# A change to a kernel

A Trainium2 kernel in raw Bass. Each change is traced through the code before it is run; then its result is given, and at the end why.

## The inputs

The reference program's inputs, by name, type and shape:

~~~text
x: float32 [16, 128, 256]
ctx_2048: float32 [16, 128, 256]
pos_BxS2: int32 [16, 128]
itok_BxS_4096_4607: int32 [16, 128]
L0_attn_wq: float32 [256, 256]
L0_attn_bq: float32 [256]
L0_attn_wk: float32 [256, 256]
L0_attn_bk: float32 [256]
L0_attn_wv: float32 [256, 256]
L0_attn_bv: float32 [256]
L0_attn_wo: float32 [256, 256]
L0_attn_bo: float32 [256]
L0_xattn_ssm_kernel: float32 [16, 256]
L0_xattn_D: float32 [16]
L0_ffn_gate_w: float32 [8, 256]
L0_ffn_w13: float32 [8, 512, 256]
L0_ffn_w2: float32 [8, 256, 256]
L0_ffn_sw1: float32 [256, 256]
L0_ffn_sw2: float32 [256, 256]
L0_ffn_sw3: float32 [256, 256]
L0_ffn_expert_bias: float32 [8]
L1_attn_Wq: float32 [256, 256]
L1_attn_Wk: float32 [256, 256]
L1_attn_Wv: float32 [256, 256]
L1_attn_Wo: float32 [256, 256]
L1_xattn_Wq: float32 [2048, 256]
L1_xattn_Wk: float32 [512, 256]
L1_xattn_Wv: float32 [512, 256]
L1_xattn_Wo: float32 [256, 2048]
L1_xattn_q_norm_w: float32 [128]
L1_xattn_k_norm_w: float32 [128]
L1_ffn_gate_w: float32 [16, 256]
L1_ffn_expert_gate_up: float32 [16, 352, 256]
L1_ffn_expert_down: float32 [16, 256, 176]
L1_ffn_shared_gate_up: float32 [1408, 256]
L1_ffn_shared_down: float32 [256, 704]
L1_ffn_shared_gate_vec: float32 [1, 256]
~~~

## The kernel

This version passes the check below. Parts that the changes do not touch are left out, as marked.

~~~python
from contextlib import ExitStack
import numpy as np
import concourse.bass as bass
from concourse import mybir
F32 = mybir.dt.float32
BF16 = mybir.dt.bfloat16
I32 = mybir.dt.int32
U32 = mybir.dt.uint32
ALU = mybir.AluOpType
ACT = mybir.ActivationFunctionType
AX = mybir.AxisListType
P = 128
NB = 16
D = 256
KC = D // P
NH = 16
LN_EPS = 1e-5
class Chain:
    def __init__(self, eng, sem, per, first=0):
        self.eng, self.sem, self.per, self.first = eng, sem, per, first
    def start(self, rnd):
        self.base, self.n = self.first + rnd * self.per, 0
    def link(self, ins):
        self.n += 1
        ins.then_inc(self.sem, 1)
        self.eng.wait_ge(self.sem, self.base + self.n)
    def end(self):
        assert self.n == self.per, (self.n, self.per)
class Loads:
# ... lines 30 to 39 left out
    def fetch(self, eng):
        for k, src in self.sources.items():
            eng.dma_start(self.tiles[k][:], src).then_inc(self.sem, 16)
# ... lines 43 to 58 left out
def rounds(eng, front, back):
    front(0)
    front(1)
    back(0)
    with eng.Fori(2, NB) as b:
# ... lines 64 to 78 stand in the diff
    with eng.Fori(1, n) as i:
        body(i)
def stage_semaphores(nc, ctx, prefix):
    made = []
# ... lines 83 to 90 left out
def count(value):
    return max(value, 0) if isinstance(value, int) else value
def bcast(ap, n):
    return ap.unsqueeze(2).to_broadcast([ap.shape[0], ap.shape[1], n])
def layer_norm_stats(nc, link, r, stats, mv, ve, fence):
    link(nc.vector.bn_stats(stats[:, :], r))
    nc.vector.sem_inc(fence, 1)
    link(nc.vector.bn_aggr(mv[:, :], stats[:, :]))
    return nc.vector.tensor_scalar(ve[:, :], mv[:, 1:2], LN_EPS, None, ALU.add)
class ZeroRows:
# ... lines 101 to 104 left out
    def fetch(self, eng):
        for i in range(self.n):
            eng.dma_start(self.dram[i], self.rows).then_inc(self.sem, 16)
class Sorted:
# ... lines 109 to 122 left out
    def mark(self, nc, link, iota, idxf):
# ... lines 124 to 126 left out
        with nc.allow_low_precision(reason="the sums are 0 or 1"):
            link(nc.vector.tensor_reduce(self.mask[:, 4:4 + NB, :], self.oh.rearrange("p k b e -> p b e k"), AX.X, ALU.add))
# ... lines 129 to 137 left out
    def place(self, nc, link, ps_rank, ps_count):
        E, K, cum = self.E, self.K, self.cum
        link(nc.vector.tensor_scalar(self.tiles[:], ps_count, 1.0 / P, (P - 1) / P - (P - 1) / (2 * P), ALU.mult, ALU.add))
        link(nc.vector.tensor_scalar(cum[0][:, 8:8 + E], self.tiles[:], NEAREST, NEAREST, ALU.add, ALU.subtract))
# ... lines 142 to 144 left out
        link(nc.vector.tensor_tensor(self.base[:], self.upto, self.tiles[:], ALU.subtract))
# ... lines 146 to 149 left out
        link(nc.vector.tensor_reduce(self.slot.rearrange("p k b -> p (k b)"), self.slots.rearrange("p k b e -> p (k b) e"), AX.X, ALU.add))
        return nc.vector.tensor_copy(self.slot_u[:], self.slot[:])
    def experts(self, nc, link, number):
# ... lines 153 to 155 left out
        link(nc.vector.tensor_reduce(self.expf[:], self.past[:], AX.X, ALU.add))
# ... lines 157 to 161 left out
def mx_scales(nc, link, v, amax, scale, inv):
    link(nc.vector.tensor_reduce(amax, v, AX.X, ALU.max, apply_absolute_value=True))
# ... lines 164 to 166 left out
def mx_round(nc, link, v, m):
# ... lines 168 to 171 left out
    return nc.vector.tensor_tensor(v, v, m, ALU.subtract)
WG, WROWS, BL = 12, 4, 32
def attention_stage(nc, g, name, w, biases, causal, to_conv, ahead, mxw=None):
    HD = D // NH
    X, ident = g["X"], g["ident"]
    with ExitStack() as ctx:
        sb = lambda n, s, dt=F32: ctx.enter_context(nc.sbuf_tensor(f"{name}_{n}", s, dt))
        sem = stage_semaphores(nc, ctx, name)
# ... lines 180 to 186 stand in the diff
        kM = sb("kM", [P, KC, 2, P])
        vz = [sb(f"vz_{u}", [P, NH, 2 * HD]) for u in range(2)]
        if causal:
            mask = sb("mask", [P, 4, P], BF16)
        prob = sb("prob", [P, NH, P])
        nmax = sb("nmax", [P, 4, 4])
        sums = [sb(f"sums{u}", [P, NH]) for u in range(2)]
        probT = sb("probT", [P, NH, P])
        rec, spread, one = sb("rec", [P, NH]), sb("spread", [P, NH, HD]), sb("one", [P, 1])
        recT = sb("recT", [P, KC, P])
# ... lines 197 to 203 stand in the diff
        ps_xv = ps("ps_xv", [P, 2, D])
        ps_pT = ps("ps_pT", [P, 4, P])
        pT_bank = (ps_pT, ps_qk.rearrange("p i c s -> p (i c) s"))
        ps_o = ps("ps_o", [P, 2, KC, P])
        ps_y = ps_o.rearrange("p a c s -> p a (c s)")
# ... lines 209 to 212 left out
        pT_done, pT_in, pv_done, o_ready = sem("pT_done"), sem("pT_in"), sem("pv_done"), sem("o_ready")
        rec_ready, spread_ready, rT_done, rT_in, y_done, y_read = sem("rec_ready"), sem("spread_ready"), sem("rT_done"), sem("rT_in"), sem("y_done"), sem("y_read")
        ve_ready, rstd_ready, xn_ready, x_out = sem("ve_ready"), sem("rstd_ready"), sem("xn_ready"), sem("x_out")
        nT_done, nT_in, zeros_set = sem("nT_done"), sem("nT_in"), sem("zeros_set")
# ... lines 217 to 222 stand in the diff
            wv = [sb(f"wv{u}", [P, NBL, BL]) for u in range(2)]
            wm, wamax = sb("wm", [P, NBL, BL]), sb("wamax", [P, NBL])
            wscale, winv = ([sb(f"{n}{u}", [P, NBL]) for u in range(2)] for n in ("wscale", "winv"))
            wv_in = [sem(f"wv_in{u}") for u in range(2)]
            winv_ready, wscaled, wrounded, wq_ready, dmx = (
                sem("winv_ready"), sem("wscaled"), sem("wrounded"), sem("wq_ready"), sem("dve_mx"))
        with nc.Block() as block:
            @block.sync
            def _(sp):
                def row(b):
                    sp.wait_ge(xT_done, b)
                    sp.dma_start(xs[:], X[:, b, :]).then_inc(xs_in, 16)
                def weights(i, u):
                    if not isinstance(i, int):
# ... lines 237 to 239 left out
                if mxw:
# ... lines 241 to 245 left out
                    with sp.Fori(1, WG // 2) as j:
# ... lines 247 to 256 left out
            def _(pe):
                pe.wait_ge(w.sem, w.total)
                pe.wait_ge(zeros_set, 1)
                def x_transposed(b):
                    pe.wait_ge(xs_in, 16 * b + 16)
                    pe.wait_ge(v_in, b)
                    for c in range(KC):
                        m = nc.tensor.transpose(ps_xv[:, 0, c * P:(c + 1) * P], xs[:, c * P:(c + 1) * P], ident[:])
# ... lines 265 to 294 left out
                def probs_transposed(b, i):
# ... lines 296 to 298 left out
                    for e in range(4):
                        m = nc.tensor.transpose(pT_bank[i % 2][:, e, :], prob[:, 4 * GROUPS[i] + e, :], ident[:])
                    m.then_inc(pT_done, 1)
                def values(b, u, c):
# ... lines 303 to 311 stand in the diff
                            h = 8 * c + 2 * t + e
                            m = nc.tensor.matmul(ps_o[32 * t:32 * t + 32, 0, c, :], vz[u][:, h, :], probT[:, h, :],
                                                 start=e == 0, stop=e == 1)
                    if c == KC - 1:
                        m.then_inc(pv_done, 1)
                def sums_transposed(b):
                    pe.wait_ge(spread_ready, b + 1)
                    for c in range(KC):
                        m = nc.tensor.transpose(ps_o[:, 1, c, :], spread[:, 8 * c:8 * c + 8, :].rearrange("p h d -> p (h d)"), ident[:])
# ... lines 321 to 334 stand in the diff
                        scores(k)
                    if has(1):
                        x_transposed(k + 1)
# ... lines 338 to 345 stand in the diff
                        values(k - 1, 1 - u, 0)
                    if has(1):
                        project(k + 1)
# ... lines 349 to 352 left out
                        project_values(k + 1)
                    if has(-1):
                        output(k - 1)
# ... lines 356 to 362 stand in the diff
                if biases:
                    act.wait_ge(zeros_set, 1)
                def x_in(b):
# ... lines 366 to 368 left out
                def queries(b):
                    act.wait_ge(qk_done, b + 1)
                    act.wait_ge(s_done, b)
                    for c in range(KC):
                        if biases:
                            m = nc.scalar.activation(qT[:, c, :], ps_qk[:, 0, c, :], ACT.Identity, bias=bqs[:, c:c + 1],
# ... lines 375 to 393 left out
                def sums_in(b):
                    act.wait_ge(rT_done, b + 1)
                    act.wait_ge(o_ready, b)
                    nc.scalar.copy(recT[:], ps_o[:, 1]).then_inc(rT_in, 1)
                def result_in(b):
                    act.wait_ge(nT_done, b + 1)
                    nc.scalar.copy(g["QT"][:, :, :, b], ps_o[:, 1]).then_inc(nT_in, 1)
                def period(k, u, has):
                    if has(1):
                        x_in(k + 1)
# ... lines 404 to 411 stand in the diff
                    if has(0):
                        exps(k, u, 0)
                        exps(k, u, 1)
# ... lines 415 to 417 left out
                        sums_in(k - 1)
                    if has(0):
                        exps(k, u, 2)
# ... lines 421 to 427 stand in the diff
                if causal:
# ... lines 429 to 439 stand in the diff
                    dve.wait_ge(s_done, b)
                    for c in range(KC):
                        for e in range(2):
                            if biases:
# ... lines 444 to 449 left out
                def values_in(b, u):
# ... lines 451 to 456 left out
                    if biases:
# ... lines 458 to 461 left out
                def row_max(b):
                    dve.wait_ge(s_done, b + 1)
                    for i in range(2):
                        nc.vector.tensor_reduce(nmax[:, 2 * i:2 * i + 2], ps_s[:, 2 * i:2 * i + 2], AX.X, ALU.max,
# ... lines 466 to 469 left out
                    nc.vector.reciprocal(rec[:], sums[u][:]).then_inc(rec_ready, 1)
                def divide(b):
                    dve.wait_ge(pv_done, b + 1)
# ... lines 473 to 492 stand in the diff
                    dve.wait_ge(x_out, b + 1)
                    cb.end()
                if mxw:
                    cw = Chain(dve, dmx, 6)
# ... lines 497 to 500 left out
                def weights_rounded(i, u):
                    dve.wait_ge(wscaled, i + 1)
                    mx_round(nc, cw.link, wv[u][:], wm[:]).then_inc(wrounded, 1)
# ... lines 504 to 510 stand in the diff
                        row_max(k)
                    if quantise:
                        weight_scales(k - 2, u)
                    if has(1):
                        keys(k + 1)
                    if has(-1):
                        divide(k - 1)
                    if has(1):
                        values_in(k + 1, 1 - u)
# ... lines 520 to 529 stand in the diff
                    pool.wait_ge(rec_ready, b + 1)
                    pool.wait_ge(rT_done, b)
                    nc.gpsimd.tensor_tensor(spread[:], bcast(rec[:, :], HD), one[:, :].unsqueeze(2).to_broadcast([P, NH, HD]),
                                            ALU.mult).then_inc(spread_ready, 1)
                def weights_scaled(i, u):
                    pool.wait_ge(winv_ready, i + 1)
                    nc.gpsimd.tensor_tensor(wv[u][:], wv[u][:], bcast(winv[u][:, :], BL), ALU.mult).then_inc(wscaled, 1)
                def weights_out(i, u):
                    pool.wait_ge(wrounded, i + 1)
# ... lines 539 to 545 stand in the diff
                        weights_scaled(k - 2, u)
                        weights_out(k - 2, u)
# ... lines 548 to 554 stand in the diff
    X, ident, QT = g["X"], g["ident"], g["QT"]
    with ExitStack() as ctx:
        sb = lambda n, s, dt=F32: ctx.enter_context(nc.sbuf_tensor(f"conv_{n}", s, dt))
        sem = stage_semaphores(nc, ctx, "conv")
# ... lines 559 to 564 left out
        os_, res, mv, ve, rstd = ([sb(f"{n}{u}", shape) for u in range(2)] for n, shape in (
            ("os", [P, KC, P]), ("res", [P, D]), ("mv", [P, 2]), ("ve", [P, 1]), ("rstd", [P, 1])))
# ... lines 567 to 570 left out
        kv_ready, y_done, y_read, out_ready = sem("kv_ready"), sem("y_done"), sem("y_read"), sem("out_ready")
# ... lines 572 to 574 left out
        with nc.Block() as block:
            @block.gpsimd
            def _(pool):
# ... lines 578 to 588 left out
                def row(b, u):
                    pool.wait_ge(ve_ready, b + 1)
                    pool.wait_ge(x_out, count(b - 1))
                    nc.gpsimd.tensor_tensor(rstd[u][:, 0:1], ve[u][:, 0:1], g["mhalf"][:, 0:1], ALU.pow).then_inc(rstd_ready, 1)
                rounds2(pool, row, nothing)
            @block.tensor
            def _(pe):
                def head_pair(k):
                    h = 2 * k
                    for u in range(2):
# ... lines 599 to 601 left out
                        pe.wait_ge(y_read, count(2 * (h + u) - 2))
# ... lines 603 to 609 left out
                pe.wait_ge(y_read, 2 * H)
                def row(b, u):
                    pe.wait_ge(os_in, b + 1)
                    pe.wait_ge(res_in, count(b - 1))
                    for c in range(KC):
                        m = nc.tensor.transpose(yT[u][:, c * P:(c + 1) * P], os_[u][:, c, :], ident[:])
# ... lines 616 to 632 left out
            def _(dve):
                dve.wait_ge(w.sem, w.total)
                cr = Chain(dve, chain, 2)
# ... lines 636 to 640 left out
                def head_pair(k, ahead=True):
                    for u in range(2):
                        h = 2 * k + u
                        dve.wait_ge(y_done, h + 1)
                        for c in range(KC):
                            q = QT[:, c, bass.ds(h * I, I), :].unsqueeze(2).to_broadcast([P, I, I, NB])
                            dve.wait_ge(out_ready, count(2 * h + c - 1))
                            nc.vector.tensor_tensor(prod[c][:], y[u][:, c], q, ALU.mult).then_inc(y_read, 1)
                        if ahead:
                            diagonal(h + 2, u)
                        for c in range(KC):
                            dve.wait_ge(y_read, 2 * h + c + 1)
                            nc.vector.tensor_reduce(outT[:, c, bass.ds(h * I, I), :], prod[c].rearrange("p i j b -> p j b i"),
                                                    AX.X, ALU.add).then_inc(out_ready, 1)
# ... lines 655 to 658 left out
                def front(b, u):
                    cr.start(b)
                    dve.wait_ge(oT_done, b + 1)
                    nc.vector.tensor_tensor(res[u][:], yT[u], X[:, b, :], ALU.add).then_inc(res_in, 1)
                    dve.wait_ge(res_in, b + 1)
                    dve.wait_ge(rstd_ready, count(b - 1))
                    layer_norm_stats(nc, cr.link, res[u][:], stats, mv[u], ve[u], fence).then_inc(ve_ready, 1)
                    cr.end()
                def back(b, u):
                    dve.wait_ge(rstd_ready, b + 1)
                    nc.vector.tensor_scalar(X[:, b, :], res[u][:], mv[u][:, 0:1], rstd[u][:, 0:1], ALU.subtract,
# ... lines 670 to 675 left out
def prepare_stage(nc, g, q, w13q, w2q, pos_dram, cos_t, sin_t, ahead):
    E = 8
    HF, N = RHD // 2, NB * 2
    with ExitStack() as ctx:
        sb = lambda n, s, dt=F32: ctx.enter_context(nc.sbuf_tensor(f"pr_{n}", s, dt))
# ... lines 681 to 686 left out
        with nc.Block() as block:
# ... lines 688 to 709 left out
            def _(dve):
                dve.wait_ge(loaded, 32)
                ch = Chain(dve, steps, 2 + 2 * 6 + 1)
# ... lines 713 to 715 left out
                for i, (quarter, shift) in enumerate(((0.0, 0.0), (0.25, np.pi / 2))):
                    ch.link(nc.vector.tensor_scalar(turns[:], ang[:], 1 / (2 * np.pi), quarter, ALU.mult, ALU.add))
                    ch.link(nc.vector.tensor_scalar(turns[:], turns[:], NEAREST, NEAREST, ALU.add, ALU.subtract))
# ... lines 719 to 728 left out
            def _(act):
                def pair(k):
                    for u in range(2):
                        i = 2 * k + u
                        act.wait_ge(t_done, i + 1)
                        if isinstance(k, int) and k >= E // 2:
# ... lines 735 to 747 left out
def mx_limits(nc, link, v, amax, least, most):
    link(nc.vector.tensor_reduce(amax, v, AX.X, ALU.max, apply_absolute_value=True))
# ... lines 750 to 759 left out
def sparse_mx_stage(nc, g, w, w13q, w2q, zeroed, xbuf, ybuf, ahead):
# ... lines 761 to 765 left out
    X, ident, ident_b = g["X"], g["ident"], g["ident_b"]
    with ExitStack() as ctx:
        sb = lambda n, s, dt=F32: ctx.enter_context(nc.sbuf_tensor(f"mx_{n}", s, dt))
        bank = [ctx.enter_context(nc.psum_tensor(f"mx_bank{i}", [P, 512], F32)) for i in (0, 1, 4, 5, 6, 7)]
# ... lines 770 to 791 left out
        stats, mv, ve, rstd = sb("stats", [P, 6]), sb("mv", [P, NB, 2]), sb("ve", [P, NB]), sb("rstd", [P, NB])
# ... lines 793 to 800 left out
        ps_y = [bank[2 + u].rearrange("p (t d) -> p t d", t=2) for u in range(2)]
# ... lines 802 to 813 left out
        sums, ve_ready, rstd_ready, x_out, dback, fence = (
            sem("sums"), sem("ve_ready"), sem("rstd_ready"), sem("x_out"), sem("dve_back"), sem("fence"))
        blocks = lambda a: a.rearrange("p t (n k) -> p (t n) k", k=MXBL)
        def groups(period, eng, lead, lag):
            def peeled(k):
                period(k // 2, k % 2, lambda i: 0 <= k + i < G)
            for k in range(-lead, 4):
                peeled(k)
            with eng.Fori(2, G // 2 - 1) as j:
                for u in range(2):
                    period(j, u, lambda i: True)
            for k in range(G - 2, G + lag):
                peeled(k)
        with nc.Block() as block:
            @block.sync
            def _(sp):
# ... lines 830 to 832 left out
                def period(j, u, has):
                    k = 2 * j + u
                    if has(0):
                        if not isinstance(k, int) or k >= 2:
# ... lines 837 to 842 left out
                groups(period, sp, 0, 2)
            @block.tensor
            def _(pe):
                pe.wait_ge(w.sem, w.total)
                def rows_transposed(i):
                    pe.wait_ge(qT_in, count(i - 1))
                    for r in range(QROWS):
                        for c in range(KC):
                            m = nc.tensor.transpose(ps_r[i % 2][:, r, c, :], X[:, QROWS * i + r, c * P:(c + 1) * P], ident[:])
# ... lines 852 to 863 left out
                def shared_transposed(r):
                    pe.wait_ge(sh_ready, r + 1)
                    for c in range(F // P):
                        m = nc.tensor.transpose(ps_t[:, c, :], sh[r % 2][:, c * P:(c + 1) * P], ident[:])
# ... lines 868 to 908 left out
                def group_down(k, e):
                    pe.wait_ge(qh_in, k + 1)
                    for t in range(T):
                        if t % 2 == 0:
                            pe.wait_ge(y_in, count(2 * (k - 1) + t // 2 + 1))
                        for c in range(F // P):
                            m = nc.tensor.matmul(ps_y[t // 2][:, t % 2, :], hqT[k % 2][:, t, c, :],
# ... lines 916 to 945 left out
            def _(act):
# ... lines 947 to 959 left out
                def weighted(i):
                    act.wait_ge(topn_ready, 1)
                    act.wait_ge(xq_ready, count(i - 1))
                    for r in range(QROWS):
                        b = QROWS * i + r
                        for k in range(K):
                            m = nc.scalar.activation(xv[i % 2][:, r, k, :], X[:, b, :], ACT.Copy, scale=topn[:, k, b:b + 1])
                    m.then_inc(xv_ready, 1)
                def period(j, u, has):
# ... lines 969 to 980 left out
                    if has(-1):
# ... lines 982 to 985 left out
                        for i in range(2):
# ... lines 987 to 989 left out
                            nc.scalar.copy(ysb[1 - u][:, 2 * i:2 * i + 2, :], ps_y[i]).then_inc(y_in, 1)
# ... lines 991 to 997 left out
                groups(period, act, 1, 1)
# ... lines 999 to 1004 left out
            def _(dve):
                ch = Chain(dve, steps, 11 + order.links())
# ... lines 1007 to 1022 left out
                ch.link(nc.vector.tensor_reduce(top.rearrange("p k b -> p (k b)"), order.slots.rearrange("p k b e -> p (k b) e"), AX.X, ALU.add))
# ... lines 1024 to 1031 left out
                cx = Chain(dve, dx, 8)
                def quantise(i):
# ... lines 1034 to 1040 left out
                    cx.link(nc.vector.tensor_tensor(v, v, m, ALU.subtract))
# ... lines 1042 to 1047 left out
                def accumulate(r):
                    dve.wait_ge(sy_done, r + 1)
                    nc.vector.tensor_tensor(acc[:, r, :], ps_sy, X[:, r, :], ALU.add).then_inc(acc_ready, 1)
                ch_ = Chain(dve, dh, 4)
                cc = Chain(dve, dc, 1)
                def period(j, u, has):
# ... lines 1054 to 1073 left out
                cb = Chain(dve, dback, 2 * NB)
                def combine(b):
# ... lines 1076 to 1080 left out
                    layer_norm_stats(nc, cb.link, acc[:, b, :], stats, mv[:, b, :], ve[:, b:b + 1], fence).then_inc(ve_ready, 1)
                def normalise(b):
                    dve.wait_ge(rstd_ready, b + 1)
                    nc.vector.tensor_scalar(X[:, b, :], acc[:, b, :], mv[:, b, 0:1], rstd[:, b:b + 1], ALU.subtract,
                                            ALU.mult).then_inc(x_out, 1)
                for i in range(NPAIR):
                    shared_hidden(i)
                    quantise(i)
# ... lines 1089 to 1092 left out
                groups(period, dve, 0, 1)
                cb.start(0)
# ... lines 1095 to 1109 left out
                cb.end()
                dve.wait_ge(x_out, NB)
            @block.gpsimd
            def _(pool):
# ... lines 1114 to 1121 left out
                def period(j, u, has):
                    k = 2 * j + u
                    if has(0):
# ... lines 1125 to 1127 left out
                        nc.gpsimd.tensor_tensor(hv[u][:], hv[u][:], hm[u][:], ALU.subtract).then_inc(hr_ready, 1)
                groups(period, pool, 0, 0)
# ... lines 1130 to 1139 left out
                for b in range(NB):
                    pool.wait_ge(ve_ready, b + 1)
                    nc.gpsimd.tensor_tensor(rstd[:, b:b + 1], ve[:, b:b + 1], g["mhalf"][:, 0:1], ALU.pow).then_inc(rstd_ready, 1)
# ... lines 1143 to 1146 left out
def rounds2(eng, front, back):
# ... lines 1148 to 1150 left out
    with eng.Fori(1, NB // 2) as k:
# ... lines 1152 to 1156 left out
def woven(eng, slot, n=8):
# ... lines 1158 to 1161 left out
    with eng.Fori(0, NB // 2 - 1) as k:
# ... lines 1163 to 1165 left out
def cross_stage(nc, g, w, ctx_rows, cos_t, sin_t, ahead):
    H, KH, HD, HF = 16, 4, RHD, RHD // 2
    REP, NG, NT, NP_ = H // KH, KH, 2, H // 2
    EPS, SCALE = 1e-6, float(np.float32(1.0) / np.sqrt(np.float32(HD)))
    X, ident = g["X"], g["ident"]
    with ExitStack() as ctx:
        sb = lambda n, s, dt=F32: ctx.enter_context(nc.sbuf_tensor(f"x_{n}", s, dt))
        ps = lambda n, s, dt=F32: ctx.enter_context(nc.psum_tensor(f"x_{n}", s, dt))
# ... lines 1174 to 1190 left out
        res = sb("res", [P, D])
        stats, mv, ve, rstd = sb("stats", [P, 6]), sb("mv", [P, 2]), sb("ve", [P, 1]), sb("rstd", [P, 1])
# ... lines 1193 to 1195 left out
        ps_y = ps_p.rearrange("p t e s -> p (t e s)")[:, 0:D]
        ps_o = ps("o", [P, REP, P])
        QBANK = (2, 3, 0, 1)
        sem = stage_semaphores(nc, ctx, "x")
        S = {n: sem(n) for n in (
            "xs_in", "cT_in", "xT_done", "xT_in", "k_done", "v_done", "v_in", "q_done", "ksq_ready", "qsq_ready",
            "k_parts", "k_mean", "q_parts", "k_ready", "kT_done", "kT_in", "q_ready", "qT_done", "qT_in", "q_mean", "rq_ready", "rs_ready",
            "tabs_ready", "s_done", "nb_ready", "exp_ready", "p_ready", "pT_done", "pT_in", "pv_done", "oT_in", "y_done", "y_read",
            "ve_ready", "rstd_ready", "x_out", "fence", "max_ready", "dve_back", "pool_front", "ns_ready", "rsum_ready")}
        with nc.Block() as block:
            @block.sync
            def _(sp):
                def row(b):
                    sp.wait_ge(S["xT_done"], b)
                    sp.dma_start(xs[:], X[:, b, :]).then_inc(S["xs_in"], 16)
                    sp.wait_ge(S["v_done"], 2 * b)
                    sp.dma_start(cT[:], ctx_rows[b] if isinstance(b, int) else
# ... lines 1213 to 1217 left out
            def _(pe):
# ... lines 1219 to 1224 left out
                def keys_transposed(b, i):
                    pe.wait_ge(S["k_ready"], NT * b + i + 1)
                    for h in range(KH):
                        m = nc.tensor.transpose(F[i][:, h, :], kr[i][:, h, :], ident[:])
# ... lines 1229 to 1231 left out
                def queries_transposed(b, j):
                    pe.wait_ge(S["q_ready"], NG * b + j + 1)
                    for h in range(REP):
                        m = nc.tensor.transpose(F[QBANK[j]][:, h, :], qr[:, j, h, :], ident[:])
                    m.then_inc(S["qT_done"], 1)
                def front(b, u, i):
                    if i == 0:
                        pe.wait_ge(S["xs_in"], 16 * b + 16)
                        pe.wait_ge(S["qT_in"], NG * b)
                        for c in range(KC):
                            m = nc.tensor.transpose(F[0][:, c, :], xs[:, c * P:(c + 1) * P], ident[:])
# ... lines 1243 to 1270 left out
                def probs_transposed(b, i):
                    pe.wait_ge(S["p_ready"], NP_ * b + i + 1)
                    pe.wait_ge(S["pT_in"], NP_ * b + i)
                    if i == 0:
                        pe.wait_ge(S["y_read"], b)
                    for e in range(2):
                        for kt in range(NT):
                            m = nc.tensor.transpose(ps_p[:, kt, e, :], prob[i % 2][:, e, kt * P:(kt + 1) * P], ident[:])
                    m.then_inc(S["pT_done"], 1)
                def values(b, u, j):
                    pe.wait_ge(S["pT_in"], NP_ * b + 2 * j + 2)
                    pe.wait_ge(S["oT_in"], NG * b + j)
                    for kt in range(NT):
                        m = nc.tensor.matmul(ps_o.rearrange("p r d -> p (r d)"), v[u][:, kt, j * HD:(j + 1) * HD],
                                             pT[j % 2][:, kt].rearrange("p r s -> p (r s)"), start=kt == 0, stop=kt == NT - 1)
                    m.then_inc(S["pv_done"], 1)
                def output(b):
                    for h in range(H):
                        if h % REP == 0:
                            pe.wait_ge(S["oT_in"], NG * b + h // REP + 1)
                        m = nc.tensor.matmul(ps_y, oT[:, h, :], wo[:, h, :], start=h == 0, stop=h == H - 1)
# ... lines 1292 to 1312 left out
            def _(act):
# ... lines 1314 to 1356 left out
                def values_in(b, j):
# ... lines 1358 to 1360 left out
                    nc.scalar.copy(oT[:, REP * j:REP * (j + 1), :], ps_o[:]).then_inc(S["oT_in"], 1)
# ... lines 1362 to 1381 left out
            def _(dve):
# ... lines 1383 to 1385 left out
                cb = Chain(dve, S["dve_back"], 2)
                def own_part(bank, which, own_, ss, sq):
                    nc.vector.tensor_reduce(ss, sq, AX.X, ALU.add)
# ... lines 1389 to 1433 left out
                def row_max(b, u, i):
# ... lines 1435 to 1438 left out
                    nc.vector.tensor_reduce(mx[:, hs], ps_s[i % 2][:], AX.X, ALU.max).then_inc(S["max_ready"], 1)
# ... lines 1440 to 1449 left out
                def take_output(b):
                    dve.wait_ge(S["y_done"], b + 1)
                    nc.vector.tensor_tensor(res[:], ps_y, X[:, b, :], ALU.add).then_inc(S["y_read"], 1)
                def result(b):
                    cb.start(b)
                    dve.wait_ge(S["y_read"], b + 1)
                    layer_norm_stats(nc, cb.link, res[:], stats, mv, ve, S["fence"]).then_inc(S["ve_ready"], 1)
                    cb.end()
                    dve.wait_ge(S["rstd_ready"], b + 1)
                    nc.vector.tensor_scalar(X[:, b, :], res[:], mv[:, 0:1], rstd[:, 0:1], ALU.subtract,
                                            ALU.mult).then_inc(S["x_out"], 1)
                    dve.wait_ge(S["x_out"], b + 1)
                def slot(b, u, i, has):
# ... lines 1463 to 1468 left out
                    if i == 0 and has(-1):
                        result(b - 1)
# ... lines 1471 to 1483 left out
                result(NB - 1)
            @block.gpsimd
            def _(pool):
                cp = Chain(pool, S["pool_front"], NT)
# ... lines 1488 to 1516 left out
                def deviation(b):
                    pool.wait_ge(S["ve_ready"], b + 1)
                    nc.gpsimd.tensor_tensor(rstd[:, 0:1], ve[:, 0:1], g["mhalf"][:, 0:1], ALU.pow).then_inc(S["rstd_ready"], 1)
# ... lines 1520 to 1533 left out
def sparse_moe_stage(nc, g, w_sh, w_ex, zeroed, xbuf, ybuf, out):
# ... lines 1535 to 1539 left out
    X, ident = g["X"], g["ident"]
    with ExitStack() as ctx:
        sb = lambda n, s, dt=F32: ctx.enter_context(nc.sbuf_tensor(f"m_{n}", s, dt))
        bank = [ctx.enter_context(nc.psum_tensor(f"m_bank{i}", [P, 512], F32)) for i in range(8)]
# ... lines 1544 to 1556 left out
        stats, mv, ve, rstd = sb("stats", [P, 2, 6]), sb("mv", [P, NB, 2]), sb("ve", [P, NB]), sb("rstd", [P, NB])
# ... lines 1558 to 1564 left out
        ps_y = [bank[6 + u][:, 0:D] for u in range(2)]
# ... lines 1566 to 1573 left out
        hT_done, hT_in, y_done, y_read = sem("hT_done"), sem("hT_in"), sem("y_done"), sem("y_read")
        got_in = [sem(f"got_in{i}") for i in range(DEPTH)]
        sums = [sem(f"sums{u}") for u in range(2)]
        ve_ready, rstd_ready, x_out, dback, fence, stored = (
            sem("ve_ready"), sem("rstd_ready"), sem("x_out"), sem("dve_back"), sem("fence"), sem("stored"))
        def tile_periods(eng, period, lead, lag):
            def peeled(k):
                period(k // 2, k % 2, lambda i: 0 <= k + i < TILES)
            lo, hi = 4, (TILES - 4) // 2
            for k in range(-lead, lo):
                peeled(k)
            with eng.Fori(lo // 2, hi) as j:
                for u in range(2):
                    period(j, u, lambda i: True)
            for k in range(2 * hi, TILES + lag):
                peeled(k)
        with nc.Block() as block:
            @block.sync
            def _(sp):
                w_ex.fetch(sp)
                sp.wait_ge(scattered, 16 * RK * NB)
                def load(j, u, has):
                    k = 2 * j + u
                    if has(0):
                        if not isinstance(k, int) or k >= 2:
                            sp.wait_ge(xT_done, k - 1)
                        sp.dma_start(xs[u][:], xbuf[bass.ds(k * P, P), :]).then_inc(xs_in[u], 16)
                    if has(-4):
                        sp.wait_ge(y_read, k - 3)
                        sp.dma_start(ybuf[bass.ds((k - 4) * P, P), :], ysb[u][:]).then_inc(y_stored[u], 16)
                tile_periods(sp, load, 0, 4)
                for b in range(NB):
                    sp.wait_ge(x_out, b + 1)
                    sp.dma_start(out[b], X[:, b, :]).then_inc(stored, 16)
                sp.wait_ge(stored, 16 * NB)
            @block.tensor
            def _(pe):
                pe.wait_ge(w_sh.sem, w_sh.total)
                def rows_transposed(i):
                    pe.wait_ge(qT_in, count(i - 1))
                    for r in range(QROWS):
                        for c in range(KC):
                            m = nc.tensor.transpose(ps_q[i % 2][:, r, c, :], X[:, QROWS * i + r, c * P:(c + 1) * P], ident[:])
# ... lines 1617 to 1631 left out
                def shared_transposed(r, u):
                    pe.wait_ge(hs_ready, SE * r + (3 if u == 0 else SE))
                    pe.wait_ge(sT_in, count(2 * (r - 1) + u + 1))
                    for i in range(4 * u, min(4 * u + 4, NCH)):
                        n = LASTK if i == NCH - 1 else P
                        m = nc.tensor.transpose(ps_t[u][0:n, i % 4, :], hs[r % 2][:, i * P:i * P + n], ident[:])
                    m.then_inc(sT_done, 1)
                def shared_down(r, u):
# ... lines 1640 to 1642 left out
                    for i in range(4 * u, min(4 * u + 4, NCH)):
                        n = LASTK if i == NCH - 1 else P
                        m = nc.tensor.matmul(ps_y[0], hTs[0:n, i, :], wsd[0:n, i, :], start=i == 0, stop=i == NCH - 1)
# ... lines 1646 to 1658 left out
                def tokens_transposed(k):
# ... lines 1660 to 1662 left out
                    for c in range(KC):
                        m = nc.tensor.transpose(ps_x[u][:, c, :], xs[u][:, c * P:(c + 1) * P], ident[:])
                    m.then_inc(xT_done, 1)
                def hidden_transposed(k):
# ... lines 1667 to 1669 left out
                    for i in range(2):
                        m = nc.tensor.transpose(ps_t[u][0:FH, i, :], h[u][:, i * FH:(i + 1) * FH], ident[:])
# ... lines 1672 to 1680 left out
                def tile_down(k, e):
                    u = k % 2
                    pe.wait_ge(hT_in, k + 1)
                    pe.wait_ge(y_read, count(k - 1))
                    for i in range(2):
                        m = nc.tensor.matmul(ps_y[u], hT[u][:, i, :], wed[:, bass.ds(e, 1), i, :].rearrange("p a d -> p (a d)"),
# ... lines 1687 to 1717 left out
                pe.wait_ge(y_read, TILES)
# ... lines 1719 to 1769 left out
            def _(dve):
                ch = Chain(dve, steps, 11 + order.links())
# ... lines 1772 to 1774 left out
                ch.link(nc.vector.tensor_reduce(mx[:], ps_l[:, :, 0:RE], AX.X, ALU.max))
                nc.vector.tensor_tensor(lg[:], ps_l[:, :, 0:RE], bcast(mx[:, :], RE), ALU.subtract).then_inc(lg_ready, 1)
                dve.wait_ge(exp_ready, 1)
                ch.link(nc.vector.tensor_reduce(tops[:], pr[:], AX.X, ALU.add))
# ... lines 1779 to 1789 left out
                ch.link(nc.vector.tensor_reduce(tops[:], m8[:, :, 0:RK], AX.X, ALU.add))
# ... lines 1791 to 1803 left out
                def accumulate(r):
                    dve.wait_ge(sy_done, r + 1)
                    nc.vector.scalar_tensor_tensor(acc[:, r, :], ps_y[0], sig[:, r:r + 1], X[:, r, :], ALU.mult,
                                                   ALU.add).then_inc(acc_ready, 1)
                def tile_period(j, u, has):
# ... lines 1809 to 1814 left out
                    if has(-1):
# ... lines 1816 to 1818 left out
                        nc.vector.tensor_copy(ysb[1 - u][:], ps_y[1 - u]).then_inc(y_read, 1)
                cb = Chain(dve, dback, 2 * NB)
                cb.start(0)
                def combine(i):
# ... lines 1823 to 1833 left out
                    for u in range(2):
                        b = 2 * i + u
                        dve.wait_ge(sums[u], RK * (i + 1))
                        layer_norm_stats(nc, cb.link, acc[:, b, :], stats[:, u, :], mv[:, b, :], ve[:, b:b + 1], fence).then_inc(ve_ready, 1)
                def normalise(i):
                    dve.wait_ge(rstd_ready, 2 * i + 2)
                    for b in (2 * i, 2 * i + 1):
                        nc.vector.tensor_scalar(X[:, b, :], acc[:, b, :], mv[:, b, 0:1], rstd[:, b:b + 1], ALU.subtract,
# ... lines 1842 to 1861 left out
                cb.end()
            @block.gpsimd
            def _(pool):
                pool.wait_ge(slots_ready, 1)
                pool.wait_ge(zeroed.sem, zeroed.total)
                for k in range(RK):
                    for b in range(NB):
                        nc.gpsimd.indirect_dma_start(xbuf, bass.IndirectOffsetOnAxis(ap=slot_u[:, k, b:b + 1], axis=0),
                                                     X[:, b, :], None).then_inc(scattered, 16)
# ... lines 1871 to 1876 left out
                def deviation(b):
                    pool.wait_ge(ve_ready, b + 1)
                    nc.gpsimd.tensor_tensor(rstd[:, b:b + 1], ve[:, b:b + 1], g["mhalf"][:, 0:1], ALU.pow).then_inc(rstd_ready, 1)
# ... lines 1880 to 1888 left out
def build(nc, t, out):
    with ExitStack() as ctx:
        g = {}
        sb = lambda n, s, dt=F32: ctx.enter_context(nc.sbuf_tensor(n, s, dt))
        for n, s in (("X", [P, NB, D]), ("ident", [P, P]), ("half", [P, 2]), ("causal", [P, P]), ("mhalf", [P, 1]), ("iota", [P, NH]),
# ... lines 1894 to 1898 left out
        started, stored = ctx.enter_context(nc.semaphore("started")), ctx.enter_context(nc.semaphore("stored"))
# ... lines 1900 to 1904 left out
        with ExitStack() as part:
            w_a0 = Loads(nc, part, "w_a0", {
                **{k: ([P, KC, D], t["L0_attn_" + k]) for k in ("wq", "wk", "wv", "wo")},
                "bqk": ([P, 2, KC], t["L0_attn_bqk"]), "bv": ([P, D], t["L0_attn_bv"].to_broadcast([P, D])),
                "bo": ([P, D], t["L0_attn_bo"].to_broadcast([P, D]))})
# ... lines 1910 to 1914 left out
            g["QT"] = part.enter_context(nc.sbuf_tensor("QT", [P, KC, P, NB], F32))
            with nc.Block() as block:
                @block.sync
                def _(sp):
                    sp.dma_start(g["X"][:], t["x"].rearrange("b s d -> s b d")).then_inc(started, 16)
                    for n in ("ident", "half", "causal", "mhalf", "iota", "tri", "number"):
# ... lines 1921 to 1926 left out
                def _(dve):
# ... lines 1928 to 1931 left out
                    nc.vector.tensor_copy(g["ident_b"][:], g["ident"][:]).then_inc(stored, 1)
                    dve.wait_ge(stored, 1)
            attention_stage(nc, g, "a0", w_a0, True, True, True, ahead=[w_conv, zero_mx, zero_moe], mxw=(t["L0_ffn_mxw"], mxq))
# ... lines 1935 to 1939 left out
        first = ctx.enter_context(ExitStack())
        w_mx = Loads(nc, first, "w_mx", {
            "gate": ([P, KC, 8], t["L0_ffn_gate"]), "sw13": ([P, KC, 2 * D], t["L0_ffn_sw13"]),
            "sw2": ([P, KC, D], t["L0_ffn_sw2"]), "ebias": ([P, 8], t["L0_ffn_ebias"].to_broadcast([P, 8]))})
        w13q = first.enter_context(nc.sbuf_tensor("w13q", [P, 8, KC, 2 * D], BF16))
        w2q = first.enter_context(nc.sbuf_tensor("w2q", [P, 8, KC, D], BF16))
        prepare_stage(nc, g, mxq, w13q, w2q, t["pos"], cos_t, sin_t, ahead=[w_mx])
        sparse_mx_stage(nc, g, w_mx, w13q, w2q, zero_mx, scratch["mx_in"], scratch["mx_out"], ahead=[w_a1])
        first.close()
# ... lines 1949 to 2021 left out
~~~

## The check

Each version is built for the chip and then run in the instruction-level simulator with its race detector on. The run must end, and the outputs must be finite and agree with the reference within bounds. A version can fail by a data race, a semaphore race, a deadlock, NaN or inf, wrong values, a read of memory that it has not written, or a refusal by the build. The simulator fills memory that was never written with NaN and refuses most reads of bytes that still belong to an earlier tile.

## Change 1, to the kernel above

~~~diff
--- before.py
+++ after.py
@@ -64,15 +64,15 @@
         front(b)
         back(b - 1)
     back(NB - 1)
-def periods(eng, period):
+def periods(eng, period, first=1, last=2):
     def peeled(k):
         period(k, k % 2, lambda i: 0 <= k + i < NB)
-    peeled(0)
-    peeled(1)
-    with eng.Fori(1, NB // 2 - 1) as j:
+    for k in range(2 * first):
+        peeled(k)
+    with eng.Fori(first, NB // 2 - 1) as j:
         for u in range(2):
             period(2 * j + u, u, lambda i: True)
-    for k in range(NB - 2, NB + 2):
+    for k in range(NB - 2, NB + last):
         peeled(k)
 def each(eng, body, n=NB):
     body(0)
@@ -180,7 +180,7 @@
         ps = lambda n, s: ctx.enter_context(nc.psum_tensor(f"{name}_{n}", s, F32))
         if biases:
             bqk, bv, bo = w["bqk"], w["bv"], w["bo"]
-            bqs = sb("bqs", [P, KC])
+            bqs, ones_row = sb("bqs", [P, KC]), sb("ones_row", [1, P])
         xs = sb("xs", [P, D])
         xT = sb("xT", [P, KC, P])
         qT = sb("qT", [P, KC, P])
@@ -197,7 +197,7 @@
         oT = sb("oT", [P, KC, P])
         res = sb("res", [P, D])
         if to_conv:
-            xn = sb("xn", [P, D])
+            xn = [sb(f"xn{u}", [P, D]) for u in range(2)]
         stats, mv, ve, rstd = sb("stats", [P, 6]), sb("mv", [P, 2]), sb("ve", [P, 1]), sb("rstd", [P, 1])
         ps_s = ps("ps_s", [P, 4, 4, P])
         ps_qk = ps("ps_qk", [P, 2, KC, P])
@@ -217,6 +217,7 @@
         dback, fence = sem("dve_back"), sem("fence")
         PG = NH // 4
         GROUPS = (0, 2, 1, 3)
+        span = (2, 3) if to_conv else (1, 2)
         if mxw:
             mx_dram, mxq = mxw
             NBL = WROWS * D // BL
@@ -303,9 +304,8 @@
                     if c == 0:
                         pe.wait_ge(v_in, b + 1)
                         if to_conv:
-                            pe.wait_ge(nT_in, b)
-                        else:
-                            pe.wait_ge(y_read, b)
+                            pe.wait_ge(nT_in, count(b - 1))
+                        pe.wait_ge(y_read, b)
                     pe.wait_ge(pT_in, b * PG + 3 + c)
                     for e in range(2):
                         for t in range(4):
@@ -321,14 +321,17 @@
                     m.then_inc(rT_done, 1)
                 def output(b):
                     pe.wait_ge(o_ready, b + 1)
+                    if biases:
+                        nc.tensor.matmul(ps_y[:, 0, :], ones_row[0:1, :], bo[0:1, :], start=True, stop=False)
                     for c in range(KC):
                         m = nc.tensor.matmul(ps_y[:, 0, :], oT[:, c, :], w["wo"][:, c, :],
-                                             start=c == 0, stop=c == KC - 1)
+                                             start=c == 0 and not biases, stop=c == KC - 1)
                     m.then_inc(y_done, 1)
-                def result_transposed(b):
+                def result_transposed(b, u):
                     pe.wait_ge(xn_ready, b + 1)
+                    pe.wait_ge(y_read, min(b + 2, NB) if isinstance(b, int) else b + 2)
                     for c in range(KC):
-                        m = nc.tensor.transpose(ps_o[:, 1, c, :], xn[:, c * P:(c + 1) * P], ident[:])
+                        m = nc.tensor.transpose(ps_o[:, 1, c, :], xn[u][:, c * P:(c + 1) * P], ident[:])
                     m.then_inc(nT_done, 1)
                 def period(k, u, has):
                     if has(0):
@@ -338,8 +341,8 @@
                     if has(-1):
                         probs_transposed(k - 1, 0)
                         probs_transposed(k - 1, 1)
-                    if has(-2) and to_conv:
-                        result_transposed(k - 2)
+                    if has(-3) and to_conv:
+                        result_transposed(k - 3, 1 - u)
                     if has(-1):
                         probs_transposed(k - 1, 2)
                         probs_transposed(k - 1, 3)
@@ -356,7 +359,7 @@
                 x_transposed(0)
                 project(0)
                 project_values(0)
-                periods(pe, period)
+                periods(pe, period, *span)
             @block.scalar
             def _(act):
                 act.wait_ge(w.sem, w.total)
@@ -404,8 +407,8 @@
                     if has(-1):
                         probs_in(k - 1, 0)
                         probs_in(k - 1, 1)
-                    if has(-2) and to_conv:
-                        result_in(k - 2)
+                    if has(-3) and to_conv:
+                        result_in(k - 3)
                     if has(-1):
                         probs_in(k - 1, 2)
                         probs_in(k - 1, 3)
@@ -421,7 +424,7 @@
                         exps(k, u, 3)
                 x_in(0)
                 queries(0)
-                periods(act, period)
+                periods(act, period, *span)
             @block.vector
             def _(dve):
                 dve.wait_ge(w.sem, w.total)
@@ -429,11 +432,12 @@
                     nc.vector.tensor_copy(mask[:], g["causal"][:, :].unsqueeze(1).to_broadcast([P, 4, P]))
                 if biases:
                     nc.vector.tensor_scalar(bqs[:], bqk[:, 0, :], float(HD) ** -0.5, None, ALU.mult)
+                    nc.vector.memset(ones_row[:], 1.0)
                 nc.vector.memset(one[:], 1.0)
                 nc.vector.memset(vz[0][:], 0.0)
                 nc.vector.memset(vz[1][:], 0.0).then_inc(zeros_set, 1)
                 dve.wait_ge(zeros_set, 1)
-                cb = Chain(dve, dback, 3 if biases else 2)
+                cb = Chain(dve, dback, 2)
                 def keys(b):
                     dve.wait_ge(qk_done, b + 1)
                     dve.wait_ge(q_in, b + 1)
@@ -473,20 +477,16 @@
                     dve.wait_ge(rT_in, b + 1)
                     dve.wait_ge(y_done, b)
                     nc.vector.tensor_tensor(oT[:], ps_o[:, 0], recT[:], ALU.mult).then_inc(o_ready, 1)
-                def result(b):
+                def result(b, u):
                     cb.start(b)
                     dve.wait_ge(y_done, b + 1)
-                    m = nc.vector.tensor_tensor(res[:], ps_y[:, 0, :], X[:, b, :], ALU.add)
-                    if biases:
-                        cb.link(m)
-                        m = nc.vector.tensor_tensor(res[:], res[:], bo[:], ALU.add)
-                    m.then_inc(y_read, 1)
+                    nc.vector.tensor_tensor(res[:], ps_y[:, 0, :], X[:, b, :], ALU.add).then_inc(y_read, 1)
                     dve.wait_ge(y_read, b + 1)
                     layer_norm_stats(nc, cb.link, res[:], stats, mv, ve, fence).then_inc(ve_ready, 1)
                     dve.wait_ge(rstd_ready, b + 1)
                     if to_conv:
-                        dve.wait_ge(nT_done, b)
-                        nc.vector.tensor_scalar(xn[:], res[:], mv[:, 0:1], rstd[:, 0:1], ALU.subtract,
+                        dve.wait_ge(nT_done, count(b - 1))
+                        nc.vector.tensor_scalar(xn[u][:], res[:], mv[:, 0:1], rstd[:, 0:1], ALU.subtract,
                                                 ALU.mult).then_inc(xn_ready, 1)
                     nc.vector.tensor_scalar(X[:, b, :], res[:], mv[:, 0:1], rstd[:, 0:1], ALU.subtract,
                                             ALU.mult).then_inc(x_out, 1)
@@ -504,7 +504,7 @@
                     dve.wait_ge(wrounded, i + 1)
                     cw.end()
                 def period(k, u, has):
-                    quantise = mxw and not isinstance(k, int)
+                    quantise = mxw and (not isinstance(k, int) or 2 <= k < NB - 2)
                     if has(-1):
                         reciprocals(k - 1, 1 - u)
                     if has(0):
@@ -520,10 +520,10 @@
                     if quantise:
                         weights_rounded(k - 2, u)
                     if has(-1):
-                        result(k - 1)
+                        result(k - 1, 1 - u)
                 keys(0)
                 values_in(0, 0)
-                periods(dve, period)
+                periods(dve, period, *span)
             @block.gpsimd
             def _(pool):
                 def spread_reciprocals(b):
@@ -539,7 +539,7 @@
                     nc.gpsimd.tensor_tensor(mxq[:, bass.ds(i, 1), :].rearrange("p a (n k) -> p (a n) k", k=BL), wv[u][:],
                                             bcast(wscale[u][:, :], BL), ALU.mult).then_inc(wq_ready, 1)
                 def period(k, u, has):
-                    quantise = mxw and not isinstance(k, int)
+                    quantise = mxw and (not isinstance(k, int) or 2 <= k < NB - 2)
                     if has(-1):
                         spread_reciprocals(k - 1)
                     if quantise:
@@ -548,7 +548,7 @@
                     if has(-1):
                         pool.wait_ge(ve_ready, k)
                         nc.gpsimd.tensor_tensor(rstd[:, 0:1], ve[:, 0:1], g["mhalf"][:, 0:1], ALU.pow).then_inc(rstd_ready, 1)
-                periods(pool, period)
+                periods(pool, period, *span)
 def conv_stage(nc, g, w):
     H, I = 16, 8
     N = I * I * NB
~~~

### Trace

1. The diff in order.
   - `periods`: gains `first` and `last`.
   - Allocation: `ones_row` [1,P]; `xn` becomes two [P,D] tiles; `span` is (2,3) with `to_conv`, else (1,2).
   - PE `values`: nT_in falls from b to b-1; the y_read wait now always applies.
   - PE `output`: a K=1 bias matmul goes in front.
   - PE `result_transposed`: takes u, gains a y_read wait, and moves from k-2 to k-3.
   - ACT `result_in`: moves to k-3.
   - DVE: memset of `ones_row`; chain length 2; the bias add is removed; xn[u] waits on nT_done b-1.
   - DVE and Pool `quantise`: also true for integers 2..13.

2. Loop coverage. With (2,3), k = 0..3 are peeled, `Fori(2, 7)` gives k = 4..13, and the tail is `range(14, 19)`, k = 14..18. `has(-3)` holds for k = 3..18, so rows 0..15 are each transposed once. With (1,2) the trips are 0,1, then 2..13, then 14..17, as before. The quantise trips are k = 2..13, so i = 0..11, which is WG = 12; k = 2,3 now arrive as integers. The body of `weight_scales` is left out, but the printed waits `winv_ready, i + 1` and `wrounded, i + 1` are valid at i = 0. Coverage agrees.

3. Bias path. Who writes `ones_row` before PE reads it? DVE's memset stands before the vz memset carrying `zeros_set`, on a queue the Trainium skill calls strict FIFO, and PE opens with `pe.wait_ge(zeros_set, 1)`. `bo` is loaded by `w_a0`, covered by `pe.wait_ge(w.sem, w.total)`. Shapes: stationary [1,128], moving [1,256], output [128,256] fp32, 1 KiB of a bank. The first matmul has start=True and the next has start False because of `not biases`, so the sum is bias plus two products. The removed `cb.link(m)` leaves the two links in `layer_norm_stats`, equal to `Chain(dve, dback, 2)`. The path holds.

4. Buffer xn. DVE `result(b, 1 - u)` runs at k = b+1, so the slot is b's parity. PE uses `1 - u` at k = b+3, also b's parity: row 0 at k=3, u=1, slot 0. Before overwriting, DVE waits nT_done >= b-1, meaning row b-2 has been transposed: b=2 waits 1, b=15 waits 14. At k=3 PE `result_transposed(0, 0)` needs xn_ready 1 and y_read 2, supplied by DVE results 0 and 1 at k=1 and k=2. No cycle appears. For row 14 at k=17, y_read 16 comes from result(15) at k=16, and for row 15 `min(17,16)` gives 16. Reachable.

5. PSUM bank of `ps_o`. [P,2,2,128] fp32 is 2048 bytes, one bank holding both halves; `ps_y` is the same storage. Can the transpose of row k-3 meet DVE's read of `ps_y` for row k-2? It waits y_read k-1, precisely that read. Can `values(k-1)` meet it? It waits y_read k-1 too. DVE's `divide` read precedes o_ready, which `output` awaits, and `divide` itself waits rT_in, so ACT's `sums_in` read is finished as well. These close.

6. ACT's read in `result_in` against later PE writes, middle trip k=8: PE transposes row 5, ACT copies it and raises nT_in to 6; `values(7,...)` waits `count(6)` = 6. The next transpose, row 6 at k=9, follows those values in PE order, so it lies behind ACT's read. First trips: `values(2)` at k=3 waits nT_in 1, supplied by result_in(0) in that same period. This also agrees.

7. Last trips by hand.
   - k=16: PE transposes row 13, `values(15)` waits nT_in 14, then come sums and `output(15)`.
   - k=17: `has(-1)` asks for row 16, false; `has(0)` and `has(1)` are false. Only `result_transposed(14, 0)` remains; it writes `ps_o[:, 1]` and raises nT_done to 15.
   - k=18: only `result_transposed(15, 1)`, writing the same `ps_o[:, 1, c, :]`.

   Meanwhile ACT's result_in(14) waits nT_done 15 and reads `ps_o[:, 1]`, raising nT_in to 15. Does PE wait for nT_in 15 before row 15? Its waits are `xn_ready, b + 1` = 16 and `y_read` = 16.

8. Could either wait carry ACT's read transitively? xn_ready 16 is DVE's result(15) at k=16, which waits y_done 16, y_read 16, rstd_ready 16 and nT_done 14. The rstd comes from Pool after ve_ready. None follows nT_in 15; ACT's copy of row 14 comes after nT_done 15, and DVE asks only for 14. The only printed PE wait on nT_in sits in `values`, whose last call was at k=16 asking for 14. Before the change row 14 was transposed at k=16 ahead of `values(15)`, whose wait for nT_in 15 ordered row 15 after the copy. The deeper lag and smaller count remove that cover in the drain.

9. Weight of it. PE's transposes of row 15 write the very bytes ACT's copy of row 14 reads, and the Trainium skill says PE writing and ScalarE reading one bank and quadrant together is a collision. DVE's statistics and Pool's pow probably delay xn_ready 16 past the copy, so the numbers may come out right, but nothing orders the accesses.

10. Remaining places. `xn` adds 1 KiB and `ones_row` 512 bytes per partition; the total cannot be formed from the printed lines. In the second attention stage `to_conv` appears off, since the conv stage follows only a0, and its y_read wait is unchanged there.

11. Forecast: build, semaphore counts and values look consistent. The earliest fault is the unordered pair at the end of stage a0: ACT's copy of row 14 against PE's transpose of row 15, present on every schedule as a missing order, which the race detector should report.

Verdict before the run: it fails with a data race (chance of passing: 7 in 100).

### Result

The version failed with a data race.

~~~text
PsumBankConflict: PSUM bank conflict (core 0): PE WRITE(a0_ps_o) and the earlier Activation READ(a0_ps_o) both use PSUM bank 7, partitions 0-31, and nothing orders them: the earlier instruction is Activation instruction #406 and engine PE is only synchronized with Activation instructions through #405.
Prior Instruction I-1354 : ACT TensorCopy wait:S[a0_nT_done]>=15 out=[dt.float32@QT_set+14:[[4096, 128], [16, 256]]] in=[dt.float32@a0_ps_o_set+256:[[512, 128], [1, 256]]]  update:S[a0_nT_in]++1
Current Instruction I-930 :  PE Matmult wait:S[a0_y_read]>=16 out=[dt.float32@a0_ps_o_set+256:[[512, 128], [1, 128]]] in=[dt.float32@ident_set:[[128, 128], [1, 128]], dt.float32@a0_xn1_set:[[256, 128], [1, 128]]] start_tensor_calc=True stop_tensor_calc=True is_transpose=True tile_size=(128, 128) tile_position=(0, 0) 
~~~

## Trying a fix

Steps 7 and 8 found this pair: PE #I-930, transposing row 15 from `a0_xn1` with only `y_read` 16, against ACT #I-1354, copying row 14. The repair is a wait for `nT_in` at b inside `result_transposed`, which covers every row, drain included.

~~~diff
--- before.py
+++ after.py
@@ -330,4 +330,5 @@
                 def result_transposed(b, u):
                     pe.wait_ge(xn_ready, b + 1)
+                    pe.wait_ge(nT_in, b)
                     pe.wait_ge(y_read, min(b + 2, NB) if isinstance(b, int) else b + 2)
                     for c in range(KC):
~~~

Row 15 now waits for `nT_in` 15, raised by ACT's copy of row 14 at k=17, which needs only `nT_done` 15 from PE's earlier trip, so no cycle forms. In middle trips `values` has already waited for the same count. The patch adds no storage or increment. The remaining risk is a fault in a later stage or in the numbers that the first stop hid, which seems small because `values`, the xn slots and the bias sum check out. Chance of passing: 90 in 100.

The patched version passed the check.

The run confirms that the added wait on `nT_in` at b orders row 15's transpose after ACT's copy of row 14, and that the check finds no further fault behind it; the patched version was not run on a chip. The try's "with only `y_read` 16" names the one wait printed with I-930: the code also waits for `xn_ready` 16 there, and step 8 shows that this wait does not cover ACT's copy either. It cures the fault. It gives up only the unordered overlap in the drain, since in earlier periods `values` has already waited for the same count. The deeper lag and both `xn` slots stay.

## Why change 1 failed

Two engines that use one PSUM bank and quadrant must be ordered: the check enforces this, and the Trainium skill's PSUM page gives the reason. Before the change, the `nT_in` wait in `values` stood between every two transposes, the last two included. By that page an overlap on a chip raises `PSUM_COLLISION` and can return wrong data, so the fault could do harm on a chip. No run shows whether the two accesses would overlap in time there.

The trace in hindsight. The forecast was right. Step 7 decided it by running k=17 and k=18 by hand, and step 8 closed the indirect routes through `xn_ready` and `y_read`. Step 2 rested on the left-out body of `weight_scales`, and step 10 took the second stage's `to_conv` and the space total as unprinted. Step 9's "probably delay xn_ready 16 past the copy" is a guess about timing that no run shows. The pass of the patched version settles, for the simulator, the doubts about the K=1 bias matmul, the two `xn` slots, the integer quantise periods and the space.

To carry over. When a software pipeline gets a deeper lag and a wait count is lowered to match, run the drain periods by hand. Once the step that holds a wait has made its last call, that wait protects the buffer only up to the count which the last call asked for.
